# A change to a kernel

A Trainium2 kernel in raw Bass. Each change is traced through the code before it is run; then its result is given, and at the end why.

## The inputs

The reference program's inputs, by name, type and shape:

~~~text
x: float32 [3125, 256]
src: int32 [53125]
dst: int32 [53125]
edge_attr_3: float32 [53125, 3]
L0_gnn_W: float32 [256, 256]
L0_gnn_a_src: float32 [8, 32]
L0_gnn_a_dst: float32 [8, 32]
L0_gnn_edge_W: float32 [256, 3]
L0_gnn_edge_b: float32 [256]
L0_gnn_bias: float32 [256]
L1_gnn_W1l: float32 [256, 256]
L1_gnn_b1l: float32 [256]
L1_gnn_W1r: float32 [256, 256]
L1_gnn_W2l: float32 [256, 256]
L1_gnn_b2l: float32 [256]
L1_gnn_W2r: float32 [256, 256]
L1_gnn_W3l: float32 [256, 256]
L1_gnn_b3l: float32 [256]
L1_gnn_W3r: float32 [256, 256]
L2_gnn_W: float32 [256, 256]
L2_gnn_b: float32 [256]
L3_gnn_W0: float32 [256, 256]
L3_gnn_al0: float32 [4, 64]
L3_gnn_ar0: float32 [4, 64]
L3_gnn_b0: float32 [256]
L3_gnn_W1: float32 [256, 256]
L3_gnn_al1: float32 [4, 64]
L3_gnn_ar1: float32 [4, 64]
L3_gnn_b1: float32 [256]
~~~

## The kernel

This version passes the check below. Parts that the changes do not touch are left out, as marked.

~~~python
import concourse.bass as bass
from concourse import mybir
from contextlib import ExitStack
F32 = mybir.dt.float32
I32 = mybir.dt.int32
BF16 = mybir.dt.bfloat16
ALU = mybir.AluOpType
ACT = mybir.ActivationFunctionType
AX = mybir.AxisListType
N, E, D = 3125, 53125, 256
P = 128
FC = D // P
TILES = -(-E // P)
# ... lines 14 to 25 left out
T = 8
NG = TILES // T
SLOTS = T + 1
LAYERS = [("gat_edge", 8, D + 16), ("sum", 0, D), ("sum", 0, D), ("sum", 0, D), ("sum", 0, D),
# ... lines 30 to 55 left out
def is_last(g):
    return isinstance(g, int) and g == NG - 1
def gnn_program(nc, a, out, stop):
    last_stage = NL - 1 if stop is None else stop
    ctx = ExitStack()
    with ctx:
        def sb(name, shape, dt=F32):
            return ctx.enter_context(nc.sbuf_tensor(name, shape, dt))
        def sem(name):
            return ctx.enter_context(nc.semaphore(name))
# ... lines 66 to 77 left out
        bias = sb("bias", [P, 7, FC])
        w_enc = sb("w_enc", [4 * PARTS * PARTS, D], BF16)
        ident = sb("ident", [P, P])
        iota = sb("iota", [P, T * P])
# ... lines 82 to 85 left out
        unit = sb("unit", [P, 1])
# ... lines 87 to 95 left out
        local = sb("local", [P, TILES])
# ... lines 97 to 129 left out
        sum_hot = attr_all[:, :].rearrange("p (b t n) -> p b t n", b=2, t=T)
# ... lines 131 to 159 left out
        ps = ctx.enter_context(nc.psum_tensor("ps", [P, 8, 512], F32))
# ... lines 161 to 174 left out
        gat_ps = [ps[:, 2 + b, 0:D] for b in range(2)]
        gat_den_ps = [ps[0:4, 2 + b, D:D + P] for b in range(2)]
        edge_den_ps = [ps[0:9, 2 + b, D:D + P] for b in range(2)]
        node_ps = [ps[:, 6 + b, 0:D] for b in range(2)]
        gat_node_ps = [ps[:, 6 + b, 0:D + 4] for b in range(2)]
        edge_node_ps = [ps[:, 6 + b, 0:TW] for b in range(2)]
        tables = [nc.dram_tensor(f"table{l}", (NPAD, LAYERS[l][2]), F32, kind="Internal").ap() for l in range(NL)]
        scores = {l: nc.dram_tensor(f"scores{l}", (NPAD, 4 * PARTS), BF16, kind="Internal").ap() for l in (5, 6)}
        in_tiles = nc.dram_tensor("in_tiles", (NG, T * P), BF16, kind="Internal").ap()
        attr_parts = nc.dram_tensor("attr_parts", (4 * PARTS * PARTS, PAD_E), BF16, kind="Internal").ap()
        w_edge_parts = nc.dram_tensor("w_edge_parts", (PARTS, 4, D), BF16, kind="Internal").ap()
        pen_ends = nc.dram_tensor("pen_ends", (2, TILES), F32, kind="Internal").ap()
        pen_rows = nc.dram_tensor("pen_rows", (TILES, PENS), F32, kind="Internal").ap()
        loaded = sem("loaded")
        consts = sem("consts")
        built = sem("built")
        src_landed = [sem(f"src_landed{b}") for b in range(SUM_BUFS)]
        span_landed = [sem(f"span_landed{q}") for q in range(4)]
        high_landed = [sem("high_landed0"), sem("high_landed1")]
        attr_landed = [sem("attr_landed0"), sem("attr_landed1")]
        edge_turned_ready = sem("edge_turned_ready")
        h_ready = sem("h_ready")
        prod_ready = sem("prod_ready")
        reduced = sem("reduced")
        rows_free = sem("rows_free")
        seg_landed = [sem("seg_landed0"), sem("seg_landed1")]
        seg_free = sem("seg_free")
        tables_ready = sem("tables_ready")
        aside = sem("aside")
        turned_hot_ready = sem("turned_hot_ready")
        er_ready = sem("er_ready")
        msg_ready = sem("msg_ready")
        split_step = sem("split_step")
        split_ready = sem("split_ready")
        near_gathered = sem("near_gathered")
        near_turned = sem("near_turned")
        near_held = sem("near_held")
        near_copied = sem("near_copied")
        enc_ready = sem("enc_ready")
        enc_copied = sem("enc_copied")
        tile_ready = sem("tile_ready")
        sum_ready = sem("sum_ready")
        added = sem("added")
        onehot_ready = sem("onehot_ready")
        windows_done = sem("windows_done")
        more_ready = sem("more_ready")
        more_summed = sem("more_summed")
        more_added = sem("more_added")
        node_ready = sem("node_ready")
        node_copied = sem("node_copied")
# ... lines 225 to 230 stand in the diff
        scans_ready = sem("scans_ready")
        last_ready = sem("last_ready")
        carry_ready = sem("carry_ready")
        carryT_ready = sem("carryT_ready")
        shift_ready = sem("shift_ready")
        back_ready = sem("back_ready")
        ex_ready = sem("ex_ready")
        resc_ready = sem("resc_ready")
        resc_copied = sem("resc_copied")
        dve_step = sem("dve_step")
        inv_ready = sem("inv_ready")
        den_bc = sem("den_bc")
        v_ready = sem("v_ready")
        mean_ready = sem("mean_ready")
        c_ready = sem("c_ready")
        sq_ready = sem("sq_ready")
        var_ready = sem("var_ready")
        diag_ready = sem("diag_ready")
        rstd_ready = sem("rstd_ready")
        std_ready = sem("std_ready")
        to_act = sem("to_act")
        from_act = sem("from_act")
        st_ready = sem("st_ready")
        root_ready = sem("root_ready")
        root_held = sem("root_held")
        deg_held = [sem("deg_held0"), sem("deg_held1")]
        mean_held = sem("mean_held")
        inverse_ready = sem("inverse_ready")
        row_ready = sem("row_ready")
        row_out = sem("row_out")
        stored = [sem("stored0"), sem("stored1")]
        passed = sem("passed")
        built_pe = sem("built_pe")
        score_loaded = [sem("score_loaded0"), sem("score_loaded1")]
        x_loaded = [sem(f"x_loaded{i}") for i in range(NCH)]
        class Steps:
            def __init__(self, eng, s):
                self.eng, self.s, self.base, self.k, self.i, self.per = eng, s, 0, 0, 0, 0
            def enter(self, i, per):
                self.i, self.per, self.k = i, per, 0
            def leave(self, turns):
                assert self.k == self.per, (self.k, self.per)
                self.base += turns * self.per
                self.i, self.per, self.k = 0, 0, 0
            def done(self, ins):
                self.k += 1
                ins.then_inc(self.s, 1)
                return self.base + self.i * self.per + self.k
            def wait(self, at):
                self.eng.wait_ge(self.s, at)
# ... lines 281 to 304 left out
                step(NG - SUM_BUFS + j, NG // SUM_BUFS - 1, j)
        class Turns:
            def __init__(self, eng, name):
                self.eng, self.reg = eng, eng.alloc_register(name)
                eng.reg_mov(self.reg, 0)
            def now(self):
                return self.eng.snap(self.reg, min_val=0, max_val=NL * (NG + N // P + 1))
            def next(self):
                self.eng.reg_add(self.reg, self.reg, 1)
        def row_banks(i, s, last):
            nk = CHUNKS[i][1] // P
            if s in ROOT_STAGES and not last:
                return [(6 + k // 2, range(k, min(k + 2, nk))) for k in range(0, nk, 2)]
            return [(4 + k, range(k, k + 1)) for k in range(nk)]
        def further_windows(eng, g, body):
            n = eng.value_load(windows[0:1, bass.ds(g, 1)], min_val=1, max_val=T)
            with eng.If(n > 1):
                with eng.Fori(1, n) as w:
                    body(w)
            eng.end_ifs()
        def tables_stored(eng, c):
            if c >= 0:
                eng.wait_ge(stored[c % 2], STORES[c + 1][c % 2])
        def store_tables(sp, s):
            last = s == last_stage
            def inverse_out(i):
                if s == 0 and i < NCH:
                    lo, n = CHUNKS[i]
                    sp.wait_ge(inv_ready, i + 1)
                    sp.dma_start(inv_row[:, lo:lo + n], inv[8:9, i % 2, 0:n]).then_inc(deg_held[i % 2], 16)
            inverse_out(0)
            inverse_out(1)
            for i, (lo, n) in enumerate(CHUNKS):
                nk, b = n // P, (NCH * (s + 1) + i) % 2
                inverse_out(i + 2)
                sp.wait_ge(row_out, ROWS * (s + 1) + lo // P + nk)
                w = D if last else LAYERS[s + 1][2]
                to = out if last else tables[s + 1]
                sp.dma_start(to[lo:lo + n, :].rearrange("(k p) w -> p k w", p=P), tb(w, b)[:, 0:nk, :]).then_inc(stored[b], 16)
                if not last and s + 1 in scores:
                    sp.wait_ge(split_ready, NCH * (s - 4) + i + 1)
                    sp.dma_start(scores[s + 1][lo:lo + n, :].rearrange("(k p) w -> p k w", p=P),
                                 split[:, b, 0:nk, :]).then_inc(stored[b], 16)
            if last:
                for c in (NCH * (s + 2) - 2, NCH * (s + 2) - 1):
                    tables_stored(sp, c)
        def src_rows(l, par):
            kind, _, W = LAYERS[l]
            at = par * T * (W if kind == "sum" else TW)
            return rows[:, at:at + T * W].rearrange("p (t w) -> p t w", t=T)
# ... lines 355 to 360 stand in the diff
        def gat_loop(eng, step, chain=None, per=0):
            def alone(g):
                step(g, g // SUM_BUFS, g % SUM_BUFS)
                if chain:
                    chain.flat()
            for g in range(SUM_BUFS):
                alone(g)
            body = 2 * SUM_BUFS
            with eng.Fori(0, NG // body - 1) as i:
                if chain:
                    chain.enter(i, 2 * per)
                for j in range(body):
                    step(body * i + SUM_BUFS + j, 2 * i + 1 + j // SUM_BUFS, j % SUM_BUFS)
                if chain:
                    chain.leave(NG // body - 1)
            for g in range(NG - body, NG):
                alone(g)
        def tables_landed(eng, l, par, h):
            eng.wait_ge(seg_landed[par], SEG_BEFORE[l] + SEG_LOADS[l] * (h + 1))
        def next_group(j, h, ahead):
            return (j + ahead) % SUM_BUFS, h + (j + ahead) // SUM_BUFS
        def pair_of(j, h):
            return j % 2, 2 * h + j // 2
        def edge_pe(pe, l, turns, sum_turns):
            mm = nc.tensor.matmul
            H = 8
            TH = T * H
            HS = H * SLOTS
            pe.wait_ge(row_out, ROWS * (l + 1))
            pe.wait_ge(aside, ASIDE + 16)
            def encode(m, j, h, q):
                par, turn = pair_of(j, h)
                if q == 0:
                    pe.wait_ge(attr_landed[par], 16 * (turn + 1))
                if not (q == 0 and isinstance(m, int) and m == 0):
                    pe.wait_ge(enc_copied, 4 * m + q)
                for i in range(2):
                    k = 2 * q + i
                    ins = mm(enc_ps[:, i, :], attr[:, par, k * P:(k + 1) * P], w_enc[:, :], start=True, stop=True)
                ins.then_inc(enc_ready, 1)
            def spread(m, j, h, q):
                par, turn = pair_of(j, h)
                if q == 0:
                    pe.wait_ge(edge_turned_ready, m + 1)
                pe.wait_ge(span_landed[q], 32 * (m + 1))
                if not (q == 0 and isinstance(m, int) and m == 0):
                    pe.wait_ge(prod_ready, 4 * m + q)
                for i in range(2):
                    k = 2 * q + i
                    ins = mm(ps[:, i, 0:TW], edge_turned[:, par, k, :], spans[:, k, :], start=True, stop=True)
# ... lines 411 to 449 left out
            def turn_sums(g, b):
                par = b % 2
                pe.wait_ge(node_copied, g + 1)
                if not (isinstance(g, int) and g == 0):
                    pe.wait_ge(windows_done, g - 1)
# ... lines 455 to 463 left out
            def step(g, h, j):
                n = None if is_last(g) else g + 1
                m = None if n is None or is_last(n) else n + 1
# ... lines 467 to 475 left out
                    spread(*of_m, 1)
                    encode(*of_m, 2)
                if n is not None:
                    edges(n)
                if m is not None:
                    spread(*of_m, 2)
                    encode(*of_m, 3)
                if n is not None:
                    carries(n)
                sums(g, j, 1, range(4, 6))
                sum_tiles(j % 2, j, range(6, 8)).then_inc(node_ready, 1)
                if m is not None:
                    spread(*of_m, 3)
                if n is not None:
                    turn_back(n)
                turn_sums(g, j)
                if n is not None:
                    rescales(n, j + 1)
            for q in range(4):
                encode(0, 0, 0, q)
                spread(0, 0, 0, q)
            encode(1, 1, 0, 0)
            spread(1, 1, 0, 0)
            encode(1, 1, 0, 1)
            turn_scores(0)
            spread(1, 1, 0, 1)
            encode(1, 1, 0, 2)
            edges(0)
            spread(1, 1, 0, 2)
            encode(1, 1, 0, 3)
            carries(0)
            spread(1, 1, 0, 3)
            turn_back(0)
            rescales(0, 0)
            gat_loop(pe, step)
        def sum_pe(pe, l, turns, sum_turns):
            mm = nc.tensor.matmul
            pe.wait_ge(row_out, ROWS * (l + 1))
            mean = l in MEAN_LAYERS
            def turned_inverse(into, row):
                mm(into, row, one[:, :], start=True, stop=True)
            def node_sums_of(par):
                for k in range(T):
                    ins = mm(node_ps[par % 2], sum_hot[:, par % 2, k, :], src_rows(l, par)[:, k, 0:D],
                             start=k == 0, stop=k == T - 1)
                return ins
            def turned(par):
                for f in range(FC):
                    ins = nc.tensor.transpose(sum_ps[par % 2][f], node_sums[:, par % 2, f * P:(f + 1) * P], ident[:, :])
                return ins
# ... lines 526 to 531 stand in the diff
                    turned_inverse(ps[:, 0, par:par + 1], inverse_row[par % 2])
                node_sums_of(par).then_inc(node_ready, 1)
                pe.wait_ge(node_copied, NG * l + g + 1)
                turned(par).then_inc(sum_ready, 1)
                def window(w):
                    pe.wait_ge(more_ready, turns.now() + 1)
                    if mean:
                        turned_inverse(ps[:, 1, 0:1], inverse_row[2])
                    node_sums_of(par).then_inc(more_nodes, 1)
                    pe.wait_ge(more_copied, sum_turns.now() + 1)
                    turned(par).then_inc(more_summed, 1)
                    turns.next()
                    sum_turns.next()
                further_windows(pe, g, window)
            sum_loop(pe, sum_group)
        def gat_pe(pe, l, turns, sum_turns):
            mm = nc.tensor.matmul
            H = 4
            TH = T * H
            ag, gl = NG * ATT.index(l), NG * (l - 5)
            pe.wait_ge(row_out, ROWS * (l + 1))
            def spread_scores(n, j, h):
                par = j % 2
                pe.wait_ge(turned_hot_ready, gl + n + 1)
                pe.wait_ge(near_copied, gl + n + 1)
                for k in range(T):
                    for part in range(PARTS):
                        ins = mm(er_ps[:, k * H:(k + 1) * H], turned_hot[:, par, k, :],
                                 near[:, par, k, part * H:(part + 1) * H], start=part == 0, stop=part == PARTS - 1)
                ins.then_inc(er_ready, 1)
            def turn_scores(n):
                wait_alone(pe, al_ready, ag + n + 1)
                nc.tensor.transpose(alT_ps[0:TH, :], al3[:, 0:TH], ident[:, :]).then_inc(alT_ready, 1)
            def edges(n):
                wait_alone(pe, scans_ready, ag + n + 1)
                for j, ends in ((0, fwd[0:TH + 1, P - 1:P]), (1, bwd[0:TH + 1, 0:1])):
                    ins = mm(edge_ps[:, j * H * SLOTS:(j + 1) * H * SLOTS], ends,
                             perm[:, j, :, :].rearrange("p h s -> p (h s)"), start=True, stop=True)
                ins.then_inc(last_ready, 1)
            def carries(n):
                wait_alone(pe, carry_ready, ag + n + 1)
                for j in range(2):
                    ins = mm(carry_ps[0:TH, j:j + 1], carry_th[:, j, 0:TH], one[:, :], start=True, stop=True)
                ins.then_inc(carryT_ready, 1)
            def turn_back(n):
                wait_alone(pe, shift_ready, ag + n + 1)
                nc.tensor.transpose(back_ps[:, 0:TH], shifted[0:TH, :], ident[0:TH, 0:TH]).then_inc(back_ready, 1)
            def rescales(n, par):
                if not (isinstance(n, int) and n == 0):
                    pe.wait_ge(rescaled, ag + n)
# ... lines 582 to 599 left out
            def turn_sums(g, b):
                par = b % 2
                pe.wait_ge(node_copied, NG * l + g + 1)
                pe.wait_ge(windows_done, NG * l + g - 1)
# ... lines 604 to 612 left out
            def step(g, h, j):
                n = None if is_last(g) else g + 1
# ... lines 615 to 623 left out
                if n is not None:
                    turn_back(n)
                    if not is_last(n):
# ... lines 627 to 646 left out
        def node_pe(pe, s):
# ... lines 648 to 652 left out
            if s >= 0:
                pe.wait_ge(added, NG * (s + 1) + 1)
                pe.wait_ge(windows_done, NG * (s + 1))
# ... lines 656 to 752 left out
        def edge_act(act, l):
            H = 8
            TH = T * H
            def hot(g, par, half):
                if half == 0:
                    if isinstance(g, int) and g == 0:
                        act.wait_ge(consts, CONSTS)
                        act.wait_ge(aside, ASIDE)
                    else:
                        act.wait_ge(windows_done, g - 1)
                for k in range(4 * half, 4 * half + 4):
                    ins = nc.scalar.activation(edge_hot[par][:, k, :], iota[:, 0:P], ACT.Abs, scale=-1.0,
                                               bias=local[:, bass.ds(g * T + k, 1)])
                if half == 1:
                    ins.then_inc(hot_step, 1)
                    act.wait_ge(hot_step, g + 1)
                    nc.scalar.activation(edge_hot[par], edge_hot[par], ACT.Relu, scale=-1.0, bias=unit[:, :]).then_inc(onehot_ready, 1)
            def encoded(m, q):
# ... lines 771 to 774 left out
                nc.scalar.activation(enc[:, q % 2, :, :].rearrange("p t (h d) -> p t h d", h=H)[:, :, :, 1:HEAD],
                                     enc_ps.rearrange("p t (h d) -> p t h d", h=H), ACT.Relu).then_inc(enc_copied, 1)
            def weights(n, b):
                act.wait_ge(shift_ready, n + 1)
                nc.scalar.activation(resc_h[b % 2][0:H, :], rescale[0:H, :], ACT.Exp)
                nc.scalar.activation(src_rows(l, b)[:, :, H:H + 1], unit[:, :].unsqueeze(2).broadcast_to([P, T, 1]), ACT.Copy)
# ... lines 781 to 791 left out
            def step(g, h, j):
                n = None if is_last(g) else g + 1
                m = None if n is None or is_last(n) else n + 1
# ... lines 795 to 798 left out
                if n is not None:
                    hot(n, b % 2, 0)
                if m is not None:
                    encoded(m, 2)
                if n is not None:
                    hot(n, b % 2, 1)
# ... lines 805 to 811 left out
            nc.scalar.activation(enc.rearrange("p b t (h d) -> p (b t h) d", h=H)[:, :, 0:1], unit[:, :].unsqueeze(2).broadcast_to([P, 4 * H, 1]), ACT.Copy)
            for q in range(4):
                encoded(0, q)
            hot(0, 0, 0)
            hot(0, 0, 1)
            for q in range(4):
                encoded(1, q)
            weights(0, 0)
            rescales(0, 0)
            gat_loop(act, step)
        def gat_act(act, l):
            H = 4
            TH = T * H
            ag, gl = NG * ATT.index(l), NG * (l - 5)
            def hot(g, par):
                act.wait_ge(windows_done, NG * l + g - 1)
                for k in range(T):
                    ins = nc.scalar.activation(gat_hot[par][:, k, :], iota[:, 0:P], ACT.Abs, scale=-1.0,
                                               bias=local[:, bass.ds(g * T + k, 1)])
                ins.then_inc(hot_step, 1)
                act.wait_ge(hot_step, ag + g + 1)
                nc.scalar.activation(gat_hot[par], gat_hot[par], ACT.Relu, scale=-1.0, bias=unit[:, :]).then_inc(onehot_ready, 1)
            def weights(n, b):
                act.wait_ge(shift_ready, ag + n + 1)
                nc.scalar.activation(resc_h[b % 2][0:H, :], rescale[0:H, :], ACT.Exp)
                act.wait_ge(back_ready, ag + n + 1)
                exponents = back_ps[:, 0:TH].rearrange("p (t h) -> p t h", h=H)
                nc.scalar.activation(gat_ex_ps[b % 2], exponents, ACT.Exp)
                nc.scalar.activation(src_rows(l, b)[:, :, D:D + H], exponents, ACT.Exp).then_inc(ex_ready, 1)
            def near_group(n, par):
                if not (isinstance(n, int) and n < 2):
                    act.wait_ge(er_ready, gl + n - 1)
                nc.scalar.activation(near[:, par, :, :], near_all[:, bass.ds(n * T, T), :], ACT.Copy).then_inc(near_copied, 1)
            def step(g, h, j):
                if not is_last(g):
                    if not is_last(g + 1):
                        near_group(g + 2, j % 2)
                    hot(g + 1, (j + 1) % 2)
                act.wait_ge(node_ready, NG * l + g + 1)
                nc.scalar.activation(gat_sums[:, j % 2, :], gat_node_ps[j % 2], ACT.Copy).then_inc(node_copied, 1)
                if not is_last(g):
                    weights(g + 1, (j + 1) % SUM_BUFS)
            for j in range(4):
                act.wait_ge(near_turned, 4 * (l - 5) + j + 1)
                nc.scalar.activation(near_all.rearrange("p (q j) (c w) -> p j c w q", j=4, w=4)[:, j, :, :, :], near_ps[j % 2],
                                     ACT.Copy).then_inc(near_held, 1)
            act.wait_ge(near_held, 4 * (l - 4))
            near_group(0, 0)
            near_group(1, 1)
            hot(0, 0)
# ... lines 862 to 875 stand in the diff
            last = s == last_stage
            w = D if last else LAYERS[s + 1][2]
            if s in LN_STAGES:
                lb = NCH * LN_STAGES.index(s)
            if s in FROM_ACT_STAGES:
                fb = NCH * FROM_ACT_STAGES.index(s)
            def squares(i):
                n = CHUNKS[i][1]
                act.wait_ge(c_ready, lb + i + 1)
                nc.scalar.activation(t[i % 2][:, :, 0:n], u[i % 2][:, :, 0:n], ACT.Square).then_inc(sq_ready, 1)
            def stds(i):
                nk = CHUNKS[i][1] // P
                act.wait_ge(var_ready, lb + i + 1)
                nc.scalar.activation(std[:, i % 2, 0:nk], ps[:, 2, 0:nk], ACT.Sqrt, bias=eps[:, :]).then_inc(std_ready, 1)
            def middle(i):
                if s not in FROM_ACT_STAGES or i >= NCH:
                    return
                lo, n = CHUNKS[i]
                act.wait_ge(to_act, fb + i + 1)
                if s == 3:
                    ins = nc.scalar.activation(norm[:, lo:lo + n], norm[:, lo:lo + n], ACT.Sqrt)
                if s == 4:
                    for f in range(FC):
                        ins = nc.scalar.activation(t[i % 2][:, f, 0:n], u[i % 2][:, f, 0:n], ACT.Relu, bias=bias[:, 4, f:f + 1])
                if s in (5, 6):
                    ins = nc.scalar.activation(t[i % 2][:, :, 0:n], t[i % 2][:, :, 0:n], ACT.Exp)
                ins.then_inc(from_act, 1)
            def roots_out(i):
                lo, n = CHUNKS[i]
                if s in ROOT_STAGES and not last:
                    act.wait_ge(root_ready, NCH * ROOT_STAGES.index(s) + i + 1)
                    for f in range(FC):
                        if s < 3:
                            ins = nc.scalar.activation(acc[:, f, lo:lo + n], ps[:, 4 + f, 0:n], ACT.Identity,
                                                       bias=bias[:, s + 1, f:f + 1])
                        else:
                            ins = nc.scalar.activation(acc[:, f, lo:lo + n], ps[:, 4 + f, 0:n], ACT.Copy)
                    ins.then_inc(root_held, 1)
            def rows_out(i, half):
                banks = row_banks(i, s, last)
                cut = (len(banks) + 1) // 2
                if half == 0:
                    tables_stored(act, cb + i - 2)
                for b, held in banks[:cut] if half == 0 else banks[cut:]:
                    act.wait_ge(row_ready, rb + ROW_OF[i] + held[-1] + 1)
                    nc.scalar.activation(tb(w, (cb + i) % 2)[:, held[0]:held[-1] + 1, :],
                                         ps[:, b, 0:len(held) * w].rearrange("p (k w) -> p k w", k=len(held)),
                                         ACT.Copy).then_inc(row_out, len(held))
            middle(0)
            if s in LN_STAGES:
# ... lines 926 to 942 left out
        def edge_dve(dve, l, ch, turns, sum_turns):
# ... lines 944 to 949 left out
            def turned_hots(x, j, h):
                par, turn = pair_of(j, h)
                dve.wait_ge(high_landed[par], 16 * (turn + 1))
                V.tensor_scalar(edge_turned[:, par, :, :].rearrange("p t e -> p (t e)"), high_row[:, par, :], rank[:, 0:1],
                                None, ALU.is_equal).then_inc(edge_turned_ready, 1)
# ... lines 955 to 1000 left out
            def messages(g, b, half):
# ... lines 1002 to 1005 left out
                V.tensor_tensor(z, z, x[:, :, 0:H].unsqueeze(3).broadcast_to([P, 4, H, D // H]), ALU.mult).then_inc(msg_ready, 1)
            def rescale_node(g, par):
                node = V.value_load(base[0:1, bass.ds(g, 1)], min_val=0, max_val=N)
                dve.wait_ge(resc_copied, g + 1)
                dve.wait_ge(added, g + 1)
                col = acc[:, :, bass.ds(node, 1)]
                V.tensor_tensor(col, col, resc_f[par][:, :].unsqueeze(2), ALU.mult)
# ... lines 1013 to 1019 left out
            def add_group(g, par):
                node = V.value_load(base[0:1, bass.ds(g, 1)], min_val=0, max_val=N)
                dve.wait_ge(added, g + 1)
                dve.wait_ge(rescaled, g + 1)
                dve.wait_ge(sum_ready, g + 1)
                add_window(node, par).then_inc(added, 1)
                def window(w):
                    for k in range(T):
                        ins = V.tensor_scalar(edge_hot[par][:, k, :], iota[:, bass.ds(w * P, P)],
                                              local[:, bass.ds(g * T + k, 1)], None, ALU.is_equal)
# ... lines 1030 to 1042 left out
                dve.sem_inc(windows_done, 1)
                dve.sem_inc(rows_free, 1)
            def step(g, h, j):
                n = None if is_last(g) else g + 1
                m = None if n is None or is_last(n) else n + 1
                of_n, of_x = next_group(j, h, 1), next_group(j, h, 3)
                messages(g, j, 0)
                if m is not None and not is_last(m):
# ... lines 1051 to 1087 left out
            turned_hots(1, 1, 0)
            turned_hots(2, 2, 0)
            products(1, 0)
            edge_scores(0, 0, 0)
            reductions(1, 0)
            scans(0, 0, 0)
            products(1, 1)
            carry(0, 0)
            reductions(1, 1)
            products(1, 2)
            maxima(0, 0)
            reductions(1, 2)
            products(1, 3)
            reductions(1, 3)
            ch.flat()
            gat_loop(dve, step, ch, EDGE_STEPS)
            add_group(NG - 1, 1)
        def sum_dve(dve, l, turns, sum_turns):
            V = nc.vector
            node_reg = dve.alloc_register(f"node{l}")
            def make_onehot(g, k, w, par):
                return V.tensor_scalar(sum_hot[:, par % 2, k, :], iota[:, 0:P] if w is None else iota[:, bass.ds(w * P, P)],
                                       local[:, bass.ds(g * T + k, 1)], None, ALU.is_equal)
            def add_window(node, par):
                win = acc[:, :, bass.ds(node, P)]
                return V.tensor_tensor(win, win, sums_ps[par % 2], ALU.add)
            def add_group(g, par):
                node = V.value_load(base[0:1, bass.ds(g, 1)], min_val=0, max_val=N)
                dve.wait_ge(added, NG * l + g + 1)
                dve.wait_ge(sum_ready, NG * l + g + 1)
                add_window(node, par).then_inc(added, 1)
                def window(w):
                    start = V.value_load(base[0:1, bass.ds(g, 1)], min_val=0, max_val=N)
                    dve.reg_mov(node_reg, start + w * P)
                    if l in MEAN_LAYERS:
                        V.tensor_copy(inverse_row[2], inv_row[:, bass.ds(V.snap(node_reg, min_val=0, max_val=N), P)])
                    for k in range(T):
                        ins = make_onehot(g, k, w, par)
                    ins.then_inc(more_ready, 1)
                    dve.wait_ge(more_nodes, sum_turns.now() + 1)
                    if l in MEAN_LAYERS:
                        ins = V.tensor_scalar(node_sums[:, par % 2, :], node_ps[par % 2], ps[:, 1, 0:1], None, ALU.mult)
                    else:
                        ins = V.tensor_copy(node_sums[:, par % 2, :], node_ps[par % 2])
                    ins.then_inc(more_copied, 1)
                    sum_turns.next()
                    dve.wait_ge(more_summed, turns.now() + 1)
                    add_window(V.snap(node_reg, min_val=0, max_val=N), par).then_inc(more_added, 1)
                    dve.wait_ge(more_added, turns.now() + 1)
                    turns.next()
# ... lines 1138 to 1157 stand in the diff
            H = 4
            TH = T * H
            HS = H * SLOTS
            ag, gl = NG * ATT.index(l), NG * (l - 5)
            node_reg = dve.alloc_register(f"node{l}")
            grid = lambda x: x[:, 0:TH].rearrange("p (t h) -> p t h", h=H)
            def turned_hots(n, j, h):
                par, turn = pair_of(j, h)
                tables_landed(dve, l, par, turn)
                V.tensor_scalar(turned_hot[:, par, :, :].rearrange("p t e -> p (t e)"), high_row[:, par, :], rank[:, 0:1],
                                None, ALU.is_equal).then_inc(turned_hot_ready, 1)
            def edge_scores(n, b, h):
                rows_landed(dve, l, b, h)
                dve.wait_ge(er_ready, gl + n + 1)
                ch.then(V.tensor_tensor(grid(al), er_ps.rearrange("p (t h) -> p t h", h=H), src_rows(l, b)[:, :, D:D + H], ALU.add))
                V.scalar_tensor_tensor(al3[:, 0:TH], al[:, 0:TH], 0.2, al[:, 0:TH], ALU.mult, ALU.max).then_inc(al_ready, 1)
            def scans(n, par):
                dve.wait_ge(alT_ready, ag + n + 1)
                aT, pn = alT_ps[0:TH, :], pens[0:TH, par, 0:P + 1]
                V.tensor_tensor_scan(fwd[0:TH, :], pn[:, 0:P], aT, -BIG, ALU.add, ALU.max)
                V.tensor_tensor_scan(bwd[0:TH, ::-1], pn[:, 1:P + 1][:, ::-1], aT[:, ::-1], -BIG, ALU.add,
                                     ALU.max).then_inc(scans_ready, 1)
            def carry(n, par):
                dve.wait_ge(last_ready, ag + n + 1)
                pr = gat_pen_row[0:1, par * 2 * HS:(par + 1) * 2 * HS]
                V.tensor_tensor_scan(carry_row[0:1, 0:HS], pr[:, 0:HS], edge_ps[:, 0:HS], -BIG, ALU.add, ALU.max)
                ch.then(V.tensor_tensor_scan(carry_row[0:1, HS:2 * HS][:, ::-1], pr[:, HS:2 * HS][:, ::-1],
                                             edge_ps[:, HS:2 * HS][:, ::-1], -BIG, ALU.add, ALU.max))
                V.tensor_copy(perm[TH:TH + 1, 0, :, 0:1],
                              carry_row[0:1, 0:HS].rearrange("o (h s) -> o h s", h=H)[:, :, T:SLOTS])
                into = carry_row[0:1, 0:2 * (HS + 1)].rearrange("o (j x) -> o j x", j=2)[:, :, 0:HS]
                V.tensor_copy(carry_th[:, :, 0:TH].rearrange("o j (t h) -> o j h t", h=H),
                              into.rearrange("o j (h s) -> o j h s", h=H)[:, :, :, 0:T]).then_inc(carry_ready, 1)
            def maxima(n, par):
                dve.wait_ge(scans_ready, ag + n + 1)
                ch.then(V.tensor_tensor(gat_max_ps, fwd[0:TH, :], bwd[0:TH, :], ALU.max))
                dve.wait_ge(carryT_ready, ag + n + 1)
                for j, into in ((0, gat_max_ps), (1, segmax[0:TH, :])):
                    ch.then(V.scalar_tensor_tensor(into, pens[0:TH, par, P + 1 + j * P:2 * P + 1 + j * P],
                                                   carry_ps[0:TH, j:j + 1], gat_max_ps, ALU.add, ALU.max))
                V.tensor_tensor(shifted[0:TH, :], alT_ps[0:TH, :], segmax[0:TH, :], ALU.subtract)
                V.tensor_scalar(rescale[0:H, :], carry_ps[0:H, 0:1], segmax[0:H, 0:1], 0.0, ALU.subtract,
                                ALU.min).then_inc(shift_ready, 1)
                dve.sem_inc(seg_free, 1)
            def messages(g, b, half):
                if half == 0:
                    dve.wait_ge(ex_ready, ag + g + 1)
                x = src_rows(l, b)[:, 4 * half:4 * half + 4, :]
                V.tensor_tensor(x[:, :, 0:D].rearrange("p t (h d) -> p t h d", h=H), x[:, :, 0:D].rearrange("p t (h d) -> p t h d", h=H),
                                gat_ex_ps[b % 2][:, 4 * half:4 * half + 4, :].unsqueeze(3).broadcast_to([P, 4, H, D // H]), ALU.mult).then_inc(msg_ready, 1)
            def rescale_node(g, par):
                node = V.value_load(base[0:1, bass.ds(g, 1)], min_val=0, max_val=N)
                dve.wait_ge(resc_ready, ag + g + 1)
                dve.wait_ge(added, NG * l + g + 1)
                col = acc[:, :, bass.ds(node, 1)]
                V.tensor_tensor(col, col, gat_resc_ps.unsqueeze(2), ALU.mult)
# ... lines 1214 to 1220 left out
            def add_group(g, par):
                node = V.value_load(base[0:1, bass.ds(g, 1)], min_val=0, max_val=N)
                dve.wait_ge(added, NG * l + g + 1)
                dve.wait_ge(rescaled, ag + g + 1)
                dve.wait_ge(sum_ready, NG * l + g + 1)
                add_window(node, par).then_inc(added, 1)
                def window(w):
                    for k in range(T):
                        ins = V.tensor_scalar(gat_hot[par][:, k, :], iota[:, bass.ds(w * P, P)],
                                              local[:, bass.ds(g * T + k, 1)], None, ALU.is_equal)
# ... lines 1231 to 1241 left out
                dve.sem_inc(windows_done, 1)
                dve.sem_inc(rows_free, 1)
            def step(g, h, j):
                n = None if is_last(g) else g + 1
# ... lines 1246 to 1257 left out
                if n is not None:
                    maxima(n, b % 2)
                    if not is_last(n):
# ... lines 1261 to 1276 left out
        def node_dve(dve, s, ch):
# ... lines 1278 to 1280 left out
            dve.wait_ge(added, NG * (s + 1) + 1)
# ... lines 1282 to 1286 left out
            def both(x):
                return x.unsqueeze(1).broadcast_to([P, FC, x.shape[-1]])
# ... lines 1289 to 1297 left out
            def inputs(i):
# ... lines 1299 to 1306 left out
                if s in ATT:
                    ch.then(V.tensor_tensor(x, acc[:, :, lo:lo + n], ps[:, 0:FC, 0:n], ALU.mult))
                    for f in range(FC):
                        ins = V.scalar_tensor_tensor(x[:, f, :], x[:, f, :], bias[:, s, f:f + 1],
# ... lines 1311 to 1338 left out
            def diagonals(i):
# ... lines 1340 to 1343 left out
                V.scalar_tensor_tensor(diag[:, 0:n].rearrange("p (k n) -> p k n", k=nk),
                                       ident[:, :].unsqueeze(1).broadcast_to([P, nk, P]), float(D),
                                       std[:, i % 2, 4:4 + nk].unsqueeze(2).broadcast_to([P, nk, P]),
# ... lines 1347 to 1399 left out
        def _(sp):
# ... lines 1401 to 1419 left out
            load(bias[:, :, :], a["biases"].rearrange("p (l f) -> p l f", f=FC))
# ... lines 1421 to 1438 left out
            sp.dma_start(w_enc[:, :], w_edge_parts.rearrange("k c d -> (k c) d").unsqueeze(0).broadcast_to([PARTS, PARTS * 4, D])
# ... lines 1440 to 1442 left out
            def edge_tables(x, h, par):
# ... lines 1444 to 1447 left out
                elif not is_last(x):
# ... lines 1449 to 1460 left out
                sp.dma_start(pens[0:T * 8, par, :], pen_rows[bass.ds(x * T, T), :].unsqueeze(1).broadcast_to([T, 8, PENS])
                             ).then_inc(seg_landed[par], 16)
                for j in range(2):
                    at = (2 * par + j) * 8 * SLOTS
                    sp.dma_start(edge_pen_row[0:1, at:at + 8 * SLOTS].rearrange("o (h s) -> o h s", h=8)[:, :, 1 - j:SLOTS - j],
                                 pen_ends[j:j + 1, bass.ds(x * T, T)].unsqueeze(1).broadcast_to([1, 8, T])
                                 ).then_inc(seg_landed[par], 16)
            for l in ATT:
                if l >= n_edge_layers:
                    break
                kind, H, _ = LAYERS[l]
                def seg(g, h, par, l=l, H=H):
                    sp.wait_ge(seg_free, NG * ATT.index(l) + g + 1)
                    sp.dma_start(pens[0:T * H, par, :],
                                 pen_rows[bass.ds(g * T, T), :].unsqueeze(1).broadcast_to([T, H, PENS])).then_inc(seg_landed[par], 16)
                    for j in range(2):
                        at = (2 * par + j) * H * SLOTS
                        sp.dma_start(gat_pen_row[0:1, at:at + H * SLOTS].rearrange("o (h s) -> o h s", h=H)[:, :, 1 - j:SLOTS - j],
                                     pen_ends[j:j + 1, bass.ds(g * T, T)].unsqueeze(1)
                                     .broadcast_to([1, H, T])).then_inc(seg_landed[par], 16)
# ... lines 1481 to 1496 left out
        def _(pool):
# ... lines 1498 to 1501 left out
            one_left.then(nc.gpsimd.iota(iota[:, :], pattern=[[1, T * P]], base=0, channel_multiplier=0,
                                         allow_small_or_imprecise_dtypes=True))
            one_left.then(nc.gpsimd.iota(rank[:, :], pattern=[[0, 1]], base=0, channel_multiplier=1,
# ... lines 1505 to 1530 left out
            for l in range(n_edge_layers):
                kind = LAYERS[l][0]
                if kind == "gat":
# ... lines 1534 to 1536 left out
                if kind == "gat":
# ... lines 1538 to 1541 left out
                for g in range(NG):
                    par = g % ROW_BUFS[l]
                    if kind == "gat" and g == 2:
# ... lines 1545 to 1547 left out
                    for k in range(T):
                        if kind == "gat" and g > 0 and k == T // 2:
# ... lines 1550 to 1554 left out
                        if rests(kind, g, k):
                            wait_alone(pool, src_landed[par], LANDED_BEFORE[l][par] + g // ROW_BUFS[l] * 16 * T + 16 * (k + 1))
        @block.tensor
        def _(pe):
# ... lines 1559 to 1581 left out
            for l in range(n_edge_layers):
                {"gat": gat_pe, "sum": sum_pe, "gat_edge": edge_pe}[LAYERS[l][0]](pe, l, turns, sum_turns)
                node_pe(pe, l)
        @block.scalar
        def _(act):
            node_act(act, -1)
            act.wait_ge(loaded, LOADED)
            for l in range(n_edge_layers):
                if LAYERS[l][0] == "gat_edge":
# ... lines 1591 to 1597 left out
        def _(dve):
            V = nc.vector
            ch = Steps(dve, dve_step)
            dve.sem_inc(added, 1)
            V.memset(mean_w[:, :], 1.0 / D)
            V.memset(eps[:, :], EPS)
            V.memset(unit[:, :], 1.0)
# ... lines 1605 to 1619 left out
            for m in range(FC):
                V.tensor_copy(w_table[0][:, m, 0:8], ps[:, m, 0:8])
                ins = V.tensor_copy(w_table[0][:, m, 8:TW].rearrange("p (h d) -> p h d", h=8)[:, :, 0:1], ps[:, m, 8:16].unsqueeze(2))
# ... lines 1623 to 1631 left out
            V.tensor_tensor(by_group(local), by_group(dst_idx), base[:, :].unsqueeze(2).broadcast_to([P, NG, T]), ALU.subtract)
# ... lines 1633 to 1636 left out
            ch.then(V.tensor_scalar(first_of_tile.unsqueeze(2), of_tile(dst_by_group)[:, :, 0:1], NPAD - P, None, ALU.min))
            V.tensor_tensor(of_tile(in_tile), of_tile(dst_by_group), first_of_tile.unsqueeze(2).broadcast_to([NG, T, P]), ALU.subtract)
            V.tensor_scalar(tile_at[:, :].unsqueeze(2), seg_of_tile[:, :, 1:2], NPAD - P, 4 * PARTS, ALU.min, ALU.mult)
# ... lines 1640 to 1645 left out
            for at, x, y in ((0, slice(1, P + 2), slice(0, P + 1)), (P + 1, slice(1, P + 1), slice(0, 1)),
                             (2 * P + 1, slice(1, P + 1), slice(P + 1, P + 2))):
                a, b = seg_of_tile[:, :, x], seg_of_tile[:, :, y]
                ins = V.tensor_tensor(pens_of_tile[:, :, at:at + a.shape[2]], a, b.broadcast_to(list(a.shape)), ALU.not_equal)
# ... lines 1650 to 1667 left out
            for l in range(n_edge_layers):
                dve.wait_ge(row_out, ROWS * (l + 1))
                if LAYERS[l][0] == "gat_edge":
# ... lines 1671 to 1715 left out
def kernel(**inputs):
# ... lines 1717 to 1722 left out
    for name in INS:
        arr = np.ascontiguousarray(o[name])
        arrays[f"in_{name}"] = arr
        args[name] = nc.dram_tensor(f"in_{name}", arr.shape, mybir.dt.from_np(arr.dtype), kind="ExternalInput").ap()
    out = nc.dram_tensor("out_x", (NPAD, D), F32, kind="ExternalOutput").ap()
# ... lines 1728 to 1730 left out
~~~

## The check

Each version is built for the chip and then run in the instruction-level simulator with its race detector on. The run must end, and the outputs must be finite and agree with the reference within bounds. A version can fail by a data race, a semaphore race, a deadlock, NaN or inf, wrong values, a read of memory that it has not written, or a refusal by the build. The simulator fills memory that was never written with NaN and refuses most reads of bytes that still belong to an earlier tile.

## Change 1, to the kernel above

~~~diff
--- before.py
+++ after.py
@@ -225,6 +225,7 @@
         more_nodes = sem("more_nodes")
         more_copied = sem("more_copied")
         hot_step = sem("hot_step")
+        sum_hot_step = sem("sum_hot_step")
         rescaled = sem("rescaled")
         al_ready = sem("al_ready")
         alT_ready = sem("alT_ready")
@@ -355,6 +356,8 @@
         def rows_landed(eng, l, par, h):
             eng.wait_ge(src_landed[par], LANDED_BEFORE[l][par] + (h + 1) * 16 * T)
         def rests(kind, g, k):
+            if kind == "gat_edge":
+                return k % 4 == 3
             if kind == "sum":
                 return k == T - 1 and g % 2 == 1
             return False
@@ -526,6 +529,7 @@
             def sum_group(g, h, par):
                 rows_landed(pe, l, par, h)
                 pe.wait_ge(windows_done, NG * l + g - 1)
+                pe.wait_ge(added, NG * l + g)
                 pe.wait_ge(tile_ready, NG * (l - 1) + g + 1)
                 if l == MEAN_LAYERS[0]:
                     pe.wait_ge(inverse_ready, g + 1)
@@ -862,14 +866,25 @@
             weights(0, 0)
             gat_loop(act, step)
         def sum_act(act, l):
+            def hot(g, par):
+                act.wait_ge(windows_done, NG * l + g - 1)
+                for k in range(T):
+                    ins = nc.scalar.activation(sum_hot[:, par % 2, k, :], iota[:, 0:P], ACT.Abs, scale=-1.0,
+                                               bias=local[:, bass.ds(g * T + k, 1)])
+                ins.then_inc(sum_hot_step, 1)
+                act.wait_ge(sum_hot_step, NG * (l - 1) + g + 1)
+                nc.scalar.activation(sum_hot[:, par % 2, :, :], sum_hot[:, par % 2, :, :], ACT.Relu, scale=-1.0,
+                                     bias=unit[:, :]).then_inc(tile_ready, 1)
             def step(g, h, par):
-                act.wait_ge(windows_done, NG * l + g - 1)
+                if not is_last(g):
+                    hot(g + 1, par + 1)
                 wait_alone(act, node_ready, NG * l + g + 1)
                 if l == MEAN_LAYERS[0]:
                     nc.scalar.activation(mean_of[:, bass.ds(g, 1)], ps[:, 0, par:par + 1], ACT.Copy).then_inc(mean_held, 1)
                     wait_alone(act, mean_held, g + 1)
                 nc.scalar.activation(node_sums[:, par % 2, :], node_ps[par % 2], ACT.Copy,
                                      scale=mean_of[:, bass.ds(g, 1)] if l in MEAN_LAYERS else 1.0).then_inc(node_copied, 1)
+            hot(0, 0)
             sum_loop(act, step)
         def node_act(act, s):
             cb, rb = NCH * (s + 1), ROWS * (s + 1)
@@ -1138,20 +1153,18 @@
                 further_windows(dve, g, window)
                 dve.sem_inc(windows_done, 1)
                 dve.sem_inc(rows_free, 1)
-            def hot_group(g, par):
+            def inverse_group(g, par):
                 if l == MEAN_LAYERS[0]:
                     node = V.value_load(base[0:1, bass.ds(g, 1)], min_val=0, max_val=N)
                     V.tensor_copy(inverse_row[par % 2], inv_row[:, bass.ds(node, P)]).then_inc(inverse_ready, 1)
-                V.tensor_tensor(sum_hot[:, par % 2, :, :], iota[:, 0:P].unsqueeze(1).broadcast_to([P, T, P]),
-                                local[:, bass.ds(g * T, T)].unsqueeze(2).broadcast_to([P, T, P]), ALU.is_equal).then_inc(tile_ready, 1)
             def step(g, h, par):
                 if not is_last(g):
-                    hot_group(g + 1, par + 1)
+                    inverse_group(g + 1, par + 1)
                 add_group(g, par)
             if l in MEAN_LAYERS:
                 for b in range(2):
                     dve.wait_ge(deg_held[b], 16 * ((NCH + 1 - b) // 2))
-            hot_group(0, 0)
+            inverse_group(0, 0)
             sum_loop(dve, step)
         def gat_dve(dve, l, ch, turns, sum_turns):
             V = nc.vector
~~~

### Trace

1. The hunks in order.
- Hunk 1 declares the semaphore `sum_hot_step`.
- Hunk 2 makes `rests` true for `"gat_edge"` at k = 3 and 7; it touches the Pool wait on `src_landed[par]`.
- Hunk 3 adds `pe.wait_ge(added, NG * l + g)` to `sum_group`.
- Hunk 4 adds `hot` to `sum_act`: ScalarE writes `sum_hot[:, par % 2]` from `iota`, `local`, `unit`, and increments `sum_hot_step` and `tile_ready`. The wait on `windows_done` leaves `step` and enters `hot(g + 1)`. `hot(0, 0)` runs before the loop.
- Hunk 5 removes the VectorE write of `sum_hot` and its `tile_ready` increment, and renames the rest `inverse_group`.

2. Numbers. TILES = ceil(53125 / 128) = 416, since 415 × 128 = 53120. NG = 416 / 8 = 52. The sum layers are l = 1 to 4.

3. Hunk 2. The wait is `LANDED_BEFORE[l][par] + g // ROW_BUFS[l] * 16 * T + 16 * (k + 1)`. For g = 0 this is 64 at k = 3 and 128 at k = 7 above the base. Can a later DMA's increments fill the count? The Trainium skill, "DMA: Bandwidth & Descriptors", warns that two DMAs in flight on one semaphore can meet a partial count. Here Pool itself waits after tile k, before it goes on to tile k+1, so 16 × (k + 1) is the full total of what has been issued on that slot. At k = 7 it equals the `rows_landed` target `(h + 1) * 16 * T`. The gather lines (1550 to 1554) are left out.

4. `sum_hot_step` counts. One increment per `hot` call, 52 per layer (`hot(0, 0)` plus g + 1 = 1 to 51). Layer 1, g = 0 waits for 1; g = 51 waits for 52; layer 2, g = 0 waits for 52 + 1 = 53; layer 4, g = 51 waits for 208. Each wait is for the increment just issued, so it orders the eight Abs writes before the Relu read.

5. `tile_ready` counts. The Relu increments once per group, 52 per layer, as the removed `is_equal` did. TensorE waits `NG * (l - 1) + g + 1`: 1 for (1, 0), 52 for (1, 51), 53 for (2, 0). These match.

6. Values. Abs gives |local − iota|, Relu gives max(0, 1 − that). `local` is a difference of integers and `iota` holds integers, so the result is 1 at equality and 0 elsewhere. If `sum_hot` is bf16, a distance of 1 or more still rounds to 1 or more, giving 0. `local`, `iota` and `unit` are fp32 SBUF tensors written at setup, and `bias=local[:, bass.ds(g * T + k, 1)]` is a [128, 1] operand with last index 51 × 8 + 7 = 415, inside TILES.

7. Does `hot(g + 1)` overwrite a buffer still in use? It writes half (g + 1) % 2, last used by group g − 1. Its wait is `NG * l + (g + 1) - 1` = NG·l + g, which means g groups of this layer, 0 to g − 1, have incremented `windows_done`. VectorE increments after `add_group(g − 1)`, which waited `sum_ready`, which TensorE gives after `node_sums_of` and `node_copied`. Extra windows of g − 1 end on `dve.wait_ge(more_added, ...)`. For g = 0 the target NG·l is already met at layer start. Inside a layer the overwrite is ordered after its readers.

8. Extra windows of group g: `make_onehot` writes half g % 2 on VectorE after `sum_ready` for g, so after the Relu and the TensorE reads. `hot(g + 2)` waits NG·l + g + 1, after those windows. Closed by the `windows_done` wait.

9. The removed wait in `step`. The copy into `node_sums[:, par % 2]` for g needed NG·l + g − 1. For g < 51, `hot(g + 1)` has just waited NG·l + g, stronger. For g = 51, `hot(51)` in step 50 waited NG·l + 50, the old value.

10. Deadlock? ScalarE step g waits for group g − 1 to finish on VectorE, which needs `node_copied` for g − 1, given in ScalarE step g − 1. TensorE group g needs `tile_ready` for g, given in ScalarE step g − 1. The new `added` wait: `added` starts at 1, so NG·l + g means adds of groups up to g − 2 are done, the previous user of `sum_ps[par % 2]`. For (1, 0) it is 52, met since layer 0 leaves 53. No cycle forms.

11. Layer start. `sum_hot = attr_all[:, :].rearrange(...)`: the buffer is a view on `attr_all`, which has other users. The VectorE writer was guarded: `for l in range(n_edge_layers): dve.wait_ge(row_out, ROWS * (l + 1))` stands before `sum_dve`, and all earlier VectorE waits stood before `hot_group(0, 0)`. The new `hot(0, 0)` waits only `windows_done >= NG * l - 1`: 51 for l = 1, which is groups 0 to 50 of layer 0, one short of the layer. That wait alone orders nothing of the node stage.

12. What else orders it? ScalarE runs `node_act` for stage l − 1 first (call lines 1591 to 1597 left out). There `rows_out` waits `row_ready` from TensorE, and `node_pe` waited `added` ≥ NG·(s + 1) + 1 and `windows_done` ≥ NG·(s + 1). So all TensorE and VectorE edge work of the previous layer, including the last reads of `sum_hot` and `attr`, precedes `hot(0, 0)`. Step 11's gap is closed for the edge stage.

13. Remaining: node-stage aliases of `attr_all`. `row_out` is incremented by ScalarE's own copies `tb(...) <- ps`. The old wait meant those copies had completed; the new code follows them in the ScalarE queue with no wait. The Trainium skill, "PSUM — Partial Sum Buffer", states the ScalarE queue is strict FIFO, which is issue order, not completion. If `tb` lay on `attr_all`, the old code would already have raced the last two store DMAs, since nothing that VectorE waited on before it wrote `sum_hot` came after a wait on `stored` for them; so `tb` is elsewhere. The other ScalarE accesses to `t`, `u` and `std` each carry an increment consumed by a chain that ends in `row_ready`, which ScalarE waited on. The alias lines 97 to 159 are left out.

14. `inverse_group` for l = `MEAN_LAYERS[0]`. `inverse_row[par % 2]` for g + 1 is written in VectorE step g, after `add_group(g − 1)` waited `sum_ready`; TensorE issued `turned_inverse` for g − 1 before that. Unchanged. `ps[:, 0, par]`: formerly `tile_ready` for g + 1 came from VectorE; `inverse_ready` still comes from the same point. TensorE writes bank 0 for g + 1 after waiting `node_copied` for g, which follows `mean_held`. The bank is clear.

15. What TensorE lost with the VectorE `tile_ready`: it implied `sum_ready` waits only, not completion of `add_window`. The new `added` wait now orders `turned` for g after the add of g − 2 explicitly.

16. Weighing. Counts agree, no cycle forms, values are exact. The riskiest new access is `hot(g + 1)` writing `sum_hot` behind TensorE reads and VectorE window writes, closed by `act.wait_ge(windows_done, NG * l + g - 1)`; next is `hot(0, 0)` on `attr_all`, closed through `row_ready`. The forecast is a pass.

Verdict before the run: it passes the check (chance of passing: 80 in 100).

### Result

The version passed the check. It also gave the right result on a Trainium2 chip.

## Why change 1 passed

A near version failed with a data race:

~~~text
PsumBankConflict: PSUM bank conflict (core 0): PE WRITE(ps) and the earlier DVE READ(ps) both use PSUM bank 4, partitions 0-31, and nothing orders them: the earlier instruction is DVE instruction #1746 and engine PE is only synchronized with DVE instructions through #1745.
Prior Instruction I-34974 : DVE TensorTensor out=[dt.float32@acc_set:R[DVE_tmp_34977][[6656, 128], [3328, 2], [1, 128]]] in=[dt.float32@acc_set:R[DVE_tmp_34977][[6656, 128], [3328, 2], [1, 128]], dt.float32@ps_set+2048:[[4096, 128], [512, 2], [1, 128]]] op=AluOpType.add  update:S[added]++1
[cut]
~~~

From that version to this one:

~~~diff
--- before.py
+++ after.py
@@ -530,4 +530,5 @@
                 rows_landed(pe, l, par, h)
                 pe.wait_ge(windows_done, NG * l + g - 1)
+                pe.wait_ge(added, NG * l + g)
                 pe.wait_ge(tile_ready, NG * (l - 1) + g + 1)
                 if l == MEAN_LAYERS[0]:
~~~

The change moves the `tile_ready` increment from VectorE to ScalarE. In the passing kernel VectorE raised it from `hot_group(g, ...)`, issued after `add_group(g - 2)`, so TensorE's wait on `tile_ready` likely placed its PSUM transposes for group g behind the add of group g − 2, which reads the same `sums_ps[par % 2]`. That increment is not attached to `add_window`, and for a group with one window VectorE does not wait on that add before raising it; its `dve.wait_ge(added, NG * l + g + 1)` comes only in the next group. The Trainium skill, "PSUM — Partial Sum Buffer", states that an increment on a trailing sequencer instruction does not signal that the engine instruction before it has completed, and that two engines on one bank and quadrant at the same time collide.

`pe.wait_ge(added, NG * l + g)` closes this. `added` starts at 1 and gains 52 a layer, so layer l begins at 52·l + 1, and the value 52·l + g needs the adds of groups 0 to g − 2. The near version lacks that line. Its message names a DVE TensorTensor add of `acc` and `ps` that updates `added`, which is `add_window`, against a PE write to bank 4, likely the transposes in `turned`; TensorE was synchronized through #1745, one short of #1746. Message and skill page agree.

The trace in hindsight. Steps 10 and 15 decided it: the `added` wait orders `turned` for g behind the add of g − 2, with counts that recompute (52 at layer 1, group 0; layer 0 leaves 53).

Step 15 is false in "it implied `sum_ready` waits only, not completion of `add_window`": the old kernel passed with no `added` wait in TensorE's `sum_group`, so the VectorE `tile_ready` increment, behind that add, likely gave the order.

Steps 3, 11, 12 and 13 rested on left-out lines (the gathers, the `node_act` call, the `attr_all` aliases). The pass settles them for the checker: no race on `sum_hot` at layer start and no semaphore race on `src_landed`.

To carry over. When the increment behind a wait moves from one engine to another, list what the old engine had executed before that increment and check that each such access that conflicts with the waiting engine's is still ordered by some wait; add one where nothing orders it. A `sem_inc` placed after an instruction, with no wait or drain between that covers the instruction, is not a completion signal for it; one cure, used here, is to wait on the semaphore attached to the instruction that reads the PSUM bank.
